# Row-to-tile mapping made contiguous per partition across all DRAM views and the dense fallback, with start-up waits on ScalarE and VectorE moved later

A Trainium2 kernel in raw Bass, reviewed for correctness before it was run.

## The reference

~~~python
import numpy as np
import jax
import jax.numpy as jnp
def _softmax(x, axis=-1):
    return jax.nn.softmax(x, axis=axis)
def _gelu(x):
    return jax.nn.gelu(x, approximate=True)
def _silu(x):
    return jax.nn.silu(x)
def _sigmoid(x):
    return jax.nn.sigmoid(x)
def _layernorm(x, axis=-1, eps=1e-5):
    m = jnp.mean(x, axis=axis, keepdims=True)
    v = jnp.var(x, axis=axis, keepdims=True)
    return (x - m) / jnp.sqrt(v + eps)
def _scatter_add(tgt, idx, src, axis=0):
    return tgt.at[idx].add(src)
def _segment_sum(src, seg, n):
    return jax.ops.segment_sum(src, seg, n)
kernel_name = 'mk_adj_preln_d1_adj_256_ce24c2'
def setup_inputs(seed: int = 0):
    np.random.seed(seed)
    _w = jnp.asarray
    def _rec_inputs():
        import jax
        import jax.numpy as jnp
        _gk = jax.random.key(seed)
        x = -0.000929 + 1 * jax.random.normal(jax.random.fold_in(_gk, 1), (8192, 256), jnp.float32)
        _a = jax.random.bernoulli(jax.random.fold_in(_gk, 2), 0.000488281, (8192, 8192))
        adj = _a.astype(jnp.int32)
        return x, adj
    x, adj = _rec_inputs()
    def _L0_gnn_setup():
        import jax, jax.numpy as jnp
        import numpy as np
        N, IN_F, H, D = (4096, 256, 4, 64)
        NEG_SLOPE = 0.2
        key = jax.random.key(seed)
        ks = jax.random.split(key, 8)
        s_w = 1.0 / np.sqrt(H * D)
        s_u = 1.0
        return {'inputs': jax.random.normal(ks[0], (N, IN_F), jnp.float32), 'adj_mat': jax.random.randint(ks[1], (N, N), 0, 2, jnp.int32), 'weight': jax.random.normal(ks[2], (IN_F, H * D), jnp.float32) * s_w, 'weight_u': jax.random.normal(ks[3], (H, D, 1), jnp.float32) * s_u, 'weight_v': jax.random.normal(ks[4], (H, D, 1), jnp.float32) * s_u, 'bias': jax.random.normal(ks[5], (1, H * D), jnp.float32) * s_w, 'proj_w': jax.random.normal(ks[6], (H * D, IN_F), jnp.float32) * (1.0 / np.sqrt(IN_F)), 'proj_b': jax.random.normal(ks[7], (H * D,), jnp.float32) * (1.0 / np.sqrt(IN_F))}
    _L0_gnn_all = _L0_gnn_setup()
    _L0_gnn_in = {k: v for k, v in _L0_gnn_all.items() if k in ('weight', 'weight_u', 'weight_v', 'bias', 'proj_w', 'proj_b', )}
    del _L0_gnn_all
    return {
        "x": x,
        "adj": adj,
        "L0_gnn_weight": _L0_gnn_in["weight"],
        "L0_gnn_weight_u": _L0_gnn_in["weight_u"],
        "L0_gnn_weight_v": _L0_gnn_in["weight_v"],
        "L0_gnn_bias": _L0_gnn_in["bias"],
        "L0_gnn_proj_w": _L0_gnn_in["proj_w"],
        "L0_gnn_proj_b": _L0_gnn_in["proj_b"],
    }
def reference(x, adj, L0_gnn_weight, L0_gnn_weight_u, L0_gnn_weight_v, L0_gnn_bias, L0_gnn_proj_w, L0_gnn_proj_b):
    import jax
    import jax.numpy as jnp
    def _L0_gnn_ref(inputs, adj_mat, weight, weight_u, weight_v, bias, proj_w, proj_b):
        import jax, jax.numpy as jnp
        import numpy as np
        N, IN_F, H, D = (4096, 256, 4, 64)
        NEG_SLOPE = 0.2
        support = (inputs @ weight).reshape(-1, H, D).transpose(1, 0, 2)
        f1 = jnp.einsum('hnd,hd->hn', support, weight_u[..., 0])[:, None, :]
        f2 = jnp.einsum('hnd,hd->hn', support, weight_v[..., 0])[:, :, None]
        scores = jax.nn.leaky_relu(f1 + f2, NEG_SLOPE)
        masked = scores * adj_mat.astype(scores.dtype)
        mask = masked != 0
        neg_inf = jnp.asarray(-jnp.inf, masked.dtype)
        m = jnp.max(jnp.where(mask, masked, neg_inf), axis=2, keepdims=True)
        m = jnp.where(jnp.isfinite(m), m, jnp.zeros_like(m))
        e = jnp.where(mask, jnp.exp(masked - m), jnp.zeros_like(masked))
        denom = e.sum(axis=2, keepdims=True)
        attn = jnp.where(denom > 0, e / jnp.where(denom > 0, denom, 1.0), jnp.zeros_like(e))
        out = jnp.einsum('hnm,hmd->hnd', attn, support)
        out = out.transpose(1, 0, 2).reshape(-1, H * D)
        out = out + bias
        out = out + inputs @ proj_w.T + proj_b
        return out
    h = jnp.maximum(_layernorm(x, axis=-1), 0.0)
    x = x + _L0_gnn_ref(h, adj, L0_gnn_weight, L0_gnn_weight_u, L0_gnn_weight_v, L0_gnn_bias, L0_gnn_proj_w, L0_gnn_proj_b)
    return x
_drawn_inputs = setup_inputs
def setup_inputs(seed=0):
    import zlib
    import numpy as np
    out = dict(_drawn_inputs(seed))
    spreads = {}
    factors = {}
    for name, (base, spread) in spreads.items():
        noise = np.random.default_rng([zlib.crc32(name.encode()), seed]).standard_normal(out[name].shape)
        drawn = base * np.exp(spread * noise) if base else spread * noise
        out[name] = jnp.asarray(drawn.astype(out[name].dtype))
    for name, factor in factors.items():
        out[name] = (out[name] * factor).astype(out[name].dtype)
    return out
~~~

## The kernel before

This version passed the check below.

Parts that the change does not touch are left out, as marked.

~~~python
from contextlib import ExitStack
import concourse.bass as bass
from concourse import mybir
ALU = mybir.AluOpType
ACT = mybir.ActivationFunctionType
F32 = mybir.dt.float32
BF16 = mybir.dt.bfloat16
I32 = mybir.dt.int32
U32 = mybir.dt.uint32
AX_X = mybir.AxisListType.X
P = 128
SLOTS = 16
OWN = 5
SPILL = SLOTS - OWN
BLOCKS = OWN + 1
BITS = 8
LOAD = 4
UNITS = 4
HELD = 6
GS = 2
ALONE = 4
RING = 3
FIRST = 16
LAST = 16383
NEG = -1e30
SLOPE = 0.2
EPS = 1e-5
# ... lines 28 to 34 left out
def gat_kernel(nc, x, adj, weight, weight_u, weight_v, bias, proj_wT, proj_b, out):
    N, D = x.shape
    H, HD = weight_u.shape[0], weight_u.shape[1]
    HF = H * HD
    KC = D // P
    TILES = N // P
    WORDS = N // BITS
    UT = BITS // UNITS
    BANKS = WORDS // 512
    CANDS = 64
    SEG = WORDS // (CANDS // 8)
    ROW = HF + H
    LOADS = TILES // LOAD
    assert 2 * N - 1 == LAST and LOADS == FIRST
    groups = [(t, GS) for t in range(0, TILES - ALONE, GS)] + [(t, 1) for t in range(TILES - ALONE, TILES)]
    G = len(groups)
# ... lines 51 to 58 left out
    REC = R_F1 + H
    SENT = R_F1 - OWN
    E_OFF, E_ROW, E_F2 = R_OFF - OWN, R_ROW - OWN, R_F2 - OWN
    with ExitStack() as ctx:
        def sb(name, shape, dt=F32):
            return ctx.enter_context(nc.sbuf_tensor(name, shape, dt))
        def ps(name, shape):
            return ctx.enter_context(nc.psum_tensor(name, shape, F32))
        def sem(name):
            return ctx.enter_context(nc.semaphore(name))
        table = nc.dram_tensor("support_table", (N, ROW), F32, kind="Internal").ap()
# ... lines 70 to 75 left out
        WIDE = RING * GS * BLOCKS * ROW
        att = sb("att", [P, WIDE])
        gathered = att[:, :].rearrange("p (r b k c) -> p r b k c", r=RING, b=GS, k=BLOCKS)
        XN = 2 * LOAD * D
        x_in = att[:, 0:XN].rearrange("p (b i d) -> p b i d", b=2, i=LOAD)
        xhat = att[:, XN:2 * XN].rearrange("p (b i d) -> p b i d", b=2, i=LOAD)
        SN = 2 * 2 * LOAD * ROW
        stage = att[:, 2 * XN:2 * XN + SN].rearrange("p (b h i c) -> p b h i c", b=2, h=2, i=LOAD)
        assert 2 * XN + SN <= WIDE
        uv_tmp = out_tile[:].rearrange("p (q c) d -> p q c d", q=2)
        ident = sb("ident", [P, P])
        ones_f = sb("ones_f", [P, 1])
# ... lines 88 to 90 left out
        w_all = sb("w_all", [P, KC, 2, ROW])
        uv_row = sb("uv_row", [P, 2, HF])
        bias_row = sb("bias_row", [P, HF])
        projb_row = sb("projb_row", [P, HF])
        eps_col = sb("eps_col", [P, 1])
        pack_w = sb("pack_w", [P, BITS, P], BF16)
# ... lines 97 to 120 left out
        held = sb("held", [P, GS, SPILL])
        slot_pen = sb("slot_pen", [P, RING, GS, SPILL])
        mid = sb("mid", [P, GS])
        reach = sb("reach", [P, GS])
        distance = sb("distance", [P, GS, P])
        onehot = sb("onehot", [P, 2, GS, P])
        onehotT = sb("onehotT", [P, RING, GS, P])
        edge_rec = sb("edge_rec", [P, 2, GS, SENT])
        edge_slot = sb("edge_slot", [P, GS])
        slot_hot = sb("slot_hot", [P, 2, GS, SPILL])
        slot_nbr = sb("slot_nbr", [P, GS, SPILL])
        edge_nbr = sb("edge_nbr", [P, GS])
        idx = sb("idx", [P, RING, GS, BLOCKS], U32)
        score = sb("score", [P, GS, BLOCKS, H])
        void = sb("void", [P, GS, BLOCKS, H])
# ... lines 136 to 162 left out
        s_dve_const = sem("dve_constants")
        s_x_in = [sem(f"x_in{b}") for b in range(2)]
        s_stats = sem("mean_var_ready")
        s_std = sem("std_ready")
        s_xhat = sem("xhat_ready")
        s_xT = sem("xT_ready")
        s_hT = sem("hT_ready")
        s_proj = sem("projected")
        s_staged = sem("staged")
        s_basev = sem("base_partial")
        s_based = sem("base_ready")
        s_rows_out = [sem(f"table_rows_out{b}") for b in range(2)]
        s_adj_in = [sem(f"adj_in{b}") for b in range(HELD)]
        s_adj_used = sem("adj_used")
        s_words_seen = sem("words_seen")
# ... lines 178 to 189 left out
        s_idx_spill = sem("spill_indices_ready")
        s_gather = [sem(f"rows_gathered{b}") for b in range(RING)]
        s_score = sem("slot_scores_ready")
        s_row = sem("row_scores_ready")
# ... lines 194 to 199 left out
        s_out = sem("out_ready")
        s_stored = [sem(f"out_stored{b}") for b in range(4)]
        s_check = sem("check_ready")
        s_missed = sem("missed_summed")
        s_flag = sem("flag_ready")
        s_gate_dve = sem("gate_dve")
        d_init = sem("dense_tile_ready")
        d_adj_in = sem("dense_adj_in")
        d_diag = sem("dense_f1_diagonal")
        d_f1 = sem("dense_f1_spread")
        d_chain = [sem("dense_max_chain"), sem("dense_sum_chain")]
        d_shift = sem("dense_shifted")
        d_exp = sem("dense_exp")
        d_expT = sem("dense_exp_transposed")
        d_expT_sb = sem("dense_exp_transposed_in_sbuf")
        d_sup_in = sem("dense_support_in")
        d_part = sem("dense_partial_product")
        d_acc = sem("dense_accumulated")
        d_tail = sem("dense_tail_chain")
        d_out = sem("dense_out_ready")
        d_stored = sem("dense_out_stored")
        adj_low = adj_raw[:].rearrange("p u s e -> p (u s e)").bitcast(mybir.dt.float8e4).rearrange(
            "p (u s e o) -> p u s e o", u=HELD, s=UT, o=4)[:, :, :, :, 0]
        dn_adj = adj_raw[:, 0:UNITS].rearrange("p u s e -> p (u s e)")
        dn_adjf = att[:, 0:P]
        dn_diag, dn_s, dn_zero, dn_e, dn_eT = (
            att[:, P + q * H * P:P + (q + 1) * H * P].rearrange("p (h m) -> p h m", h=H) for q in range(5))
        dn_rest = att[:, P + 5 * H * P:]
        dn_acc = dn_rest[:, 0:HF]
        dn_sup = dn_rest[:, HF:2 * HF]
        dn_max, dn_part, dn_ref, dn_den, dn_rden = (
            dn_rest[:, 2 * HF + q * H:2 * HF + (q + 1) * H] for q in range(5))
        dn_ones = dn_rest[:, 3 * HF:3 * HF + P]
        ps_f1 = ps_words0[:, 0:H * P].rearrange("p (h m) -> p h m", h=H)
        ps_eT = ps_words0[:, 512:512 + H * P].rearrange("p (h m) -> p h m", h=H)
        adj_v = adj.rearrange("(T p) (u e) -> T u p e", p=P, u=UNITS)
        x_v = x.rearrange("(g i p) d -> g p i d", i=LOAD, p=P)
        table_v = table.rearrange("(g i p) d -> g p i d", i=LOAD, p=P)
        out_v = out.rearrange("(t p) d -> t p d", p=P)
        adj_rows = adj.rearrange("(t p) m -> t p m", p=P)
        table_rows = table[:, 0:HF].rearrange("(t p) d -> t p d", p=P)
        POOL_CONSTS = 18
        W_LOADS = 2 * KC + 4
        block = ctx.enter_context(nc.Block())
        @block.sync
        def _(sp):
            def load_x(g):
                if g >= 2:
                    sp.wait_ge(s_xhat, LOAD * (g - 1))
                    sp.wait_ge(s_basev, LOAD * (g - 1))
                sp.dma_start(x_in[:, g % 2], x_v[g]).then_inc(s_x_in[g % 2], 16)
            def load_adj(t):
                for u in range(UNITS):
                    n = UNITS * t + u
                    if n >= HELD:
                        sp.wait_ge(s_adj_used, n - HELD + 1)
                    sp.dma_start(adj_raw[:, n % HELD].rearrange("p s e -> p (s e)"), adj_v[t, u]).then_inc(s_adj_in[n % HELD], 16)
            load_x(0)
            for dst, src in ((uv_row[:, 0, :], weight_u.rearrange("h d o -> o (h d)")),
                             (uv_row[:, 1, :], weight_v.rearrange("h d o -> o (h d)")),
                             (bias_row[:, :], bias),
                             (projb_row[:, :], proj_b.rearrange("(o d) -> o d", o=1))):
                sp.dma_start(dst, src.to_broadcast([P, HF])).then_inc(s_w_in, 16)
            for c in range(KC):
                sp.dma_start(w_all[:, c, 0, 0:HF], proj_wT[c * P:(c + 1) * P, :]).then_inc(s_w_in, 16)
                sp.dma_start(w_all[:, c, 1, 0:HF], weight[c * P:(c + 1) * P, :]).then_inc(s_w_in, 16)
            load_adj(0)
            load_x(1)
            load_adj(1)
            for g in range(2, LOADS):
                load_adj(g)
                load_x(g)
            for t in range(LOADS, TILES):
                load_adj(t)
            for b in range(4):
                sp.wait_ge(s_stored[b], 16 * (TILES // 4))
            sp.wait_ge(s_flag, 1)
            with sp.If(sp.value_load(flag[0:1, 0:1], min_val=0, max_val=1) > 0):
                with sp.Fori(0, TILES) as i:
                    sp.wait_ge(d_init, i + 1)
                    sp.dma_start(dn_adj, adj_rows[i]).then_inc(d_adj_in, 16)
                    with sp.Fori(0, TILES) as c:
                        sp.wait_ge(d_acc, TILES * i + c + i + 1)
                        sp.dma_start(dn_sup, table_rows[c]).then_inc(d_sup_in, 16)
                    sp.wait_ge(d_out, i + 1)
                    sp.dma_start(out_v[i], out_tile[:, 0, :]).then_inc(d_stored, 16)
                sp.wait_ge(d_stored, 16 * TILES)
        @block.tensor
        def _(pe):
            def transposes(t):
                pe.wait_ge(s_xhat, t + 1)
                if t >= 2:
                    pe.wait_ge(s_hT, t - 1)
                for c in range(KC):
                    mm = nc.tensor.transpose(ps_t[t % 2][:, c * P:(c + 1) * P],
                                             xhat[:, t // LOAD % 2, t % LOAD, c * P:(c + 1) * P], ident[:])
                mm.then_inc(s_xT, 1)
            def project(t):
                pe.wait_ge(s_hT, t + 1)
                if t >= 2:
                    pe.wait_ge(s_staged, t - 1)
# ... lines 301 to 313 left out
            def pack_unit(t, u):
                n = UNITS * t + u
                pe.wait_ge(s_adj_in[n % HELD], 16 * (n // HELD + 1))
                for s in range(UT):
                    for k in range(BANKS):
                        mm = nc.tensor.matmul(ps_words[buffer_of(t)][:, k * 512:(k + 1) * 512],
                                              pack_w[:, u * UT + s, :], adj_low[:, n % HELD, s, k * 512:(k + 1) * 512],
                                              start=False, stop=(u == UNITS - 1 and s == UT - 1))
                mm.then_inc(s_adj_used, 1)
            pe.wait_ge(s_pool_const, POOL_CONSTS)
            pe.wait_ge(s_dve_const, 9)
            pack_places(0)
            for u in range(UNITS):
                pack_unit(0, u)
            pe.wait_ge(s_w_in, 16 * W_LOADS)
            pe.wait_ge(s_uv, 2 * KC)
            for g in range(LOADS):
                for q in range(LOAD + 1):
                    if q < LOAD:
# ... lines 333 to 355 left out
            def row_scores(g):
                pe.wait_ge(s_score, g + 1)
                for b in range(groups[g][1]):
                    mm = nc.tensor.matmul(ps_row[:, b].rearrange("p k h -> p (k h)"), onehotT[:, g % RING, b],
                                          score_slot[:, b].rearrange("p k h -> p (k h)"), start=True, stop=True)
                mm.then_inc(s_row, 1)
# ... lines 362 to 366 left out
            def aggregate(g, b):
# ... lines 368 to 371 left out
                for k in range(BLOCKS):
                    mm = nc.tensor.matmul(ps_agg[:, b, 0:ROW], ident[:] if k < OWN else onehotT[:, g % RING, b],
                                          gathered[:, g % RING, b, k], start=(k == 0), stop=(k == BLOCKS - 1))
                mm.then_inc(s_agg, 1)
            pe.wait_ge(s_staged, TILES)
            for g in range(G + 2):
# ... lines 378 to 380 left out
                for t in new[0:1]:
                    pack_places(t)
                    for u in range(UNITS // 2):
                        pack_unit(t, u)
                if g >= 2:
# ... lines 386 to 390 left out
                for t in new[0:1]:
                    for u in range(UNITS // 2, UNITS):
                        pack_unit(t, u)
                if 0 < g <= G:
# ... lines 395 to 398 left out
                for t in new[1:]:
                    pack_places(t)
                    for u in range(UNITS):
                        pack_unit(t, u)
                if g == G + 1:
# ... lines 404 to 407 left out
            pe.wait_ge(s_flag, 1)
            with pe.If(pe.value_load(flag[0:1, 0:1], min_val=0, max_val=1) > 0):
                def spread_f1(n):
                    pe.wait_ge(d_diag, n + 1)
                    nc.tensor.matmul(ps_f1, dn_ones, dn_diag, start=True, stop=True).then_inc(d_f1, 1)
                with pe.Fori(0, TILES) as i:
                    with pe.Fori(0, TILES) as c:
                        spread_f1(2 * TILES * i + c)
                    with pe.Fori(0, TILES) as c:
                        spread_f1(2 * TILES * i + TILES + c)
                        pe.wait_ge(d_exp, TILES * i + c + 1)
                        for h in range(H):
                            mm = nc.tensor.transpose(ps_eT[:, h, :], dn_e[:, h, :], ident[:])
                        mm.then_inc(d_expT, 1)
                        pe.wait_ge(d_sup_in, 16 * (TILES * i + c + 1))
                        pe.wait_ge(d_expT_sb, TILES * i + c + 1)
                        for h in range(H):
                            mm = nc.tensor.matmul(ps_agg[:, 0, h * HD:(h + 1) * HD], dn_eT[:, h, :],
                                                  dn_sup[:, h * HD:(h + 1) * HD], start=True, stop=True)
                        mm.then_inc(d_part, 1)
        @block.scalar
        def _(act):
            step = Steps(s_act)
            def deviation(g):
                act.wait_ge(s_stats, g + 1)
                nc.scalar.activation(std[:], mean_var[:, :, 1], ACT.Sqrt, bias=eps_col[:, 0:1]).then_inc(s_std, 1)
            def transposed(t):
                act.wait_ge(s_xT, t + 1)
                if t >= 2:
                    act.wait_ge(s_proj, t - 1)
                nc.scalar.activation(hT[:, t % 2, :], ps_t[t % 2][:, 0:KC * P], ACT.Relu).then_inc(s_hT, 1)
            def staged(t):
                act.wait_ge(s_proj, t + 1)
                nc.scalar.activation(stage[:, t // LOAD % 2, :, t % LOAD, :], ps_proj[t % 2][:, :, 0:ROW],
                                     ACT.Copy).then_inc(s_staged, 1)
            act.wait_ge(s_dve_const, 9)
            deviation(0)
            for g in range(LOADS):
                for q in range(LOAD + 1):
                    if q < LOAD:
                        transposed(LOAD * g + q)
                    if q == 1 and g >= 2:
                        act.wait_ge(s_based, LOAD * (g - 1))
                        act.wait_ge(s_rows_out[g % 2], 16 * (g // 2))
                    if q > 0:
                        staged(LOAD * g + q - 1)
                    if q == 2 and g + 1 < LOADS:
                        deviation(g + 1)
                act.wait_ge(s_staged, LOAD * (g + 1))
                act.dma_start(table_v[g], stage[:, g % 2, 1]).then_inc(s_rows_out[g % 2], 16)
            def clear(g):
                size = groups[g][1]
                if g >= RING:
                    last, n = groups[g - RING]
                    act.wait_ge(s_agg, last + n)
                nc.scalar.activation(gathered[:, g % RING, 0:size, :, HF:],
                                     row_no[:, 0:size * BLOCKS * H].rearrange("p (b k h) -> p b k h", b=size, k=BLOCKS),
                                     ACT.Copy, scale=0.0, bias=NEG).then_inc(s_cleared, 1)
            def distances(g):
                first, size = groups[g]
                act.wait_ge(s_spilled, g + 1)
                if g > 0:
                    act.wait_ge(s_onehot, g)
                nc.scalar.activation(reach[:, 0:size], spilled[:, first:first + size], ACT.Square, scale=0.5)
                nc.scalar.activation(slot_pen[:, g % RING, 0:size], held[:, 0:size], ACT.Copy, scale=-NEG,
                                     bias=NEG).then_inc(s_slot_pen, 1)
                act.wait_ge(s_offset, g + 1)
                n = step(nc.scalar.activation(mid[:, 0:size], ps_list[:, GS:GS + size], ACT.Copy))
                nc.scalar.activation(record[:, first:first + size, R_OFF], ps_list[:, 0:size],
                                     ACT.Copy).then_inc(s_filed, 1)
                act.wait_ge(s_act, n)
                for b in range(size):
                    last = nc.scalar.activation(distance[:, b], edge_odd[:], ACT.Square, scale=0.5,
                                                bias=mid[:, b:b + 1])
                last.then_inc(s_distance, 1)
            def record_edges(g):
                size = groups[g][1]
                act.wait_ge(s_rec, g + 1)
                if g >= 2:
                    act.wait_ge(s_score, g - 1)
                nc.scalar.activation(edge_rec[:, g % 2, 0:size], ps_rec[:, 0:size], ACT.Copy).then_inc(s_rec_sb, 1)
            def exponential(g):
                size = groups[g][1]
                act.wait_ge(s_shifted, g + 1)
                for b in range(size):
                    last = nc.scalar.activation(gathered[:, g % RING, b, :, HF:], shifted[:, b], ACT.Exp)
                last.then_inc(s_exp, 1)
            def store_out(g):
                first, size = groups[g]
                for t in range(first, first + size):
                    act.wait_ge(s_out, t + 1)
                    act.dma_start(out_v[t], out_tile[:, t % 4, :]).then_inc(s_stored[t % 4], 16)
            for b in range(2):
                act.wait_ge(s_rows_out[b], 16 * (LOADS // 2))
            act.wait_ge(s_xhat, TILES)
            act.wait_ge(s_xT, TILES)
            act.wait_ge(s_based, TILES)
            for g in range(RING):
                clear(g)
            distances(0)
            for g in range(G + 2):
                if g < G:
                    record_edges(g)
                if 0 < g <= G:
                    exponential(g - 1)
                if RING <= g + 1 < G:
                    clear(g + 1)
                if g >= 2:
                    store_out(g - 2)
                if g + 1 < G:
                    distances(g + 1)
            act.wait_ge(s_flag, 1)
            with act.If(act.value_load(flag[0:1, 0:1], min_val=0, max_val=1) > 0):
                with act.Fori(0, TILES * TILES) as n:
                    act.wait_ge(d_shift, n + 1)
                    nc.scalar.activation(dn_e, dn_s, ACT.Exp).then_inc(d_exp, 1)
                    act.wait_ge(d_expT, n + 1)
                    nc.scalar.activation(dn_eT, ps_eT, ACT.Copy).then_inc(d_expT_sb, 1)
        @block.gpsimd
        def _(pool):
# ... lines 528 to 554 left out
            for t in range(TILES):
                g, q = t // LOAD, t % LOAD
                if q == 0:
                    pool.wait_ge(s_x_in[g % 2], 16 * (g // 2 + 1))
                pool.tensor_tensor(base[:, t], x_in[:, g % 2, q, :], bias_row[:], ALU.add).then_inc(s_basev, 1)
                pool.wait_ge(s_staged, t + 1)
                pool.tensor_copy(record[:, t, R_F2:].rearrange("p (a h) -> p a h", a=2), stage[:, g % 2, :, q, HF:])
                pool.wait_ge(s_basev, t + 1)
                pool.tensor_tensor(base[:, t], base[:, t], stage[:, g % 2, 0, q, 0:HF], ALU.add).then_inc(s_based, 1)
            for b in range(2):
                pool.wait_ge(s_rows_out[b], 16 * (LOADS // 2))
            def gather(g, b, k):
                pool.indirect_dma_start(gathered[:, g % RING, b, k, :], None, table,
                                        bass.IndirectOffsetOnAxis(idx[:, g % RING, b, k:k + 1], 0),
                                        bounds_check=N - 1, oob_is_err=False).then_inc(s_gather[g % RING], 16)
            def gather_own(g):
                pool.wait_ge(s_idx_own, g + 1)
# ... lines 572 to 583 left out
        def _(dve):
# ... lines 585 to 605 left out
            for q in range(2):
                for c in range(KC):
                    v.tensor_tensor(uv_tmp[:, q, c], w_all[:, c, 1, 0:HF], uv_row[:, q, :],
                                    ALU.mult).then_inc(s_uv_mul, 1)
            dve.wait_ge(s_uv_mul, 2 * KC)
            for q in range(2):
                for c in range(KC):
                    v.tensor_reduce(w_all[:, c, 1 - q, HF:], uv_tmp[:, q, c].rearrange("p (h d) -> p h d", h=H), AX_X,
                                    ALU.add).then_inc(s_uv, 1)
            const(v.tensor_copy(missed[:, 3:4], ones_f[:]))
            assert const.n == 9
            def pick_words(t, at):
                ps = ps_words[buffer_of(t)]
                dve.wait_ge(s_adj_used, UNITS * (t + 1))
                for s in range(CANDS // 8):
                    last = v.max(cand[:, s * 8:(s + 1) * 8], ps[:, s * SEG:(s + 1) * SEG])
# ... lines 622 to 627 left out
            def split_words(first, size, n):
# ... lines 629 to 645 left out
                return n
            for g in range(LOADS):
                dve.wait_ge(s_x_in[g % 2], 16 * (g // 2 + 1))
                if g > 0:
                    dve.wait_ge(s_std, g)
                for q in range(LOAD):
                    last = v.bn_stats(stats[:, q, :], x_in[:, g % 2, q, :])
                after(step(last))
                for q in range(LOAD):
# ... lines 655 to 659 left out
                if g >= 2:
                    dve.wait_ge(s_xT, LOAD * (g - 1))
                for q in range(LOAD):
                    v.tensor_scalar(xhat[:, g % 2, q, :], x_in[:, g % 2, q, :], mean_var[:, q, 0:1],
                                    rstd[:, q:q + 1], ALU.subtract, ALU.mult).then_inc(s_xhat, 1)
                picked = split_words(g, 1, pick_words(g, 0))
            def list_own(g):
# ... lines 667 to 671 left out
                n = step(v.tensor_single_scalar(held[:, 0:size], nbr[:, :, OWN:], 0.0, ALU.is_gt))
                if g >= RING:
                    dve.wait_ge(s_gather[g % RING], 16 * gathers[g - RING])
                v.tensor_scalar(idx[:, g % RING, 0:size, 0:OWN], nbr[:, :, 0:OWN], -1.0, float(LAST), ALU.mult,
                                ALU.add).then_inc(s_idx_own, 1)
                after(n)
                with nc.allow_low_precision(reason="counts up to 11 are exact"):
                    v.tensor_reduce(spilled[:, first:first + size], held[:, 0:size], AX_X,
                                    ALU.add).then_inc(s_spilled, 1)
# ... lines 681 to 686 left out
            def list_spill(g):
# ... lines 688 to 697 left out
                after(step(v.tensor_reduce(edge_nbr[:, 0:size], slot_nbr[:, 0:size], AX_X, ALU.add)))
                v.tensor_scalar(idx[:, g % RING, 0:size, OWN], edge_nbr[:, 0:size], -1.0, float(LAST), ALU.mult,
                                ALU.add).then_inc(s_idx_spill, 1)
                for b in range(size):
                    v.tensor_scalar(onehotT[:, g % RING, b], row_no[:], rec[:, b, E_ROW:E_ROW + 1], None, ALU.is_equal)
            def scores(g):
                first, size = groups[g]
                rows = gathered[:, g % RING, 0:size]
                sc, vd = score[:, 0:size], void[:, 0:size]
                dve.wait_ge(s_gather[g % RING], 16 * gathers[g])
                f2 = record[:, first:first + size, R_F2:R_F1]
                v.tensor_tensor(sc[:, :, 0:OWN], rows[:, :, 0:OWN, HF:],
                                f2.unsqueeze(2).to_broadcast([P, size, OWN, H]), ALU.add)
                after(step(v.tensor_tensor(sc[:, :, OWN], rows[:, :, OWN, HF:],
                                           edge_rec[:, g % 2, 0:size, E_F2:], ALU.add)))
                flat = sc.rearrange("p b k h -> p (b k h)")
# ... lines 714 to 725 left out
            def row_maximum(g):
# ... lines 727 to 729 left out
                after(step(v.tensor_tensor(row_score[:, 0:size, OWN:], ps_row[:, 0:size],
                                           slot_pen[:, g % RING, 0:size].unsqueeze(3).to_broadcast(
                                               [P, size, SPILL, H]), ALU.add)))
                after(step(v.tensor_reduce(row_max[:, 0:size], row_score[:, 0:size].rearrange("p b k h -> p b h k"),
# ... lines 734 to 747 left out
            def weigh(g):
                dve.wait_ge(s_exp, g + 1)
                for b in range(groups[g][1]):
                    rows = gathered[:, g % RING, b]
                    r = rows[:, :, 0:HF].rearrange("p k (h d) -> p k h d", h=H)
                    v.tensor_tensor(r, r, rows[:, :, HF:].unsqueeze(3).to_broadcast([P, BLOCKS, H, HD]),
                                    ALU.mult).then_inc(s_weighted, 1)
            def output(g, b):
                t = groups[g][0] + b
                dve.wait_ge(s_agg, t + 1)
                after(step(v.tensor_single_scalar(denom[:, b], ps_agg[:, b, HF:ROW], 0.5, ALU.max)))
                after(step(v.reciprocal(rdenom[:, b], denom[:, b])))
                if t >= 4:
                    dve.wait_ge(s_stored[t % 4], 16 * (t // 4))
                for h in range(H):
                    cols = slice(h * HD, (h + 1) * HD)
                    last = v.scalar_tensor_tensor(out_tile[:, t % 4, cols], ps_agg[:, b, cols], rdenom[:, b, h:h + 1],
                                                  base[:, t, cols], ALU.mult, ALU.add)
                last.then_inc(s_out, 1)
            dve.wait_ge(s_based, TILES)
            list_own(0)
            for g in range(G + 2):
                n = picked
                for at, t in enumerate(picks[g][0:1]):
                    n = pick_words(t, at)
                if g < G:
                    one_hot(g)
                if 0 < g <= G:
                    scores(g - 1)
                if g < G:
                    list_spill(g)
                if 0 < g <= G:
                    row_maximum(g - 1)
                if g >= 2:
                    output(g - 2, 0)
                for at, t in enumerate(picks[g][1:]):
                    n = pick_words(t, at + 1)
                if 0 < g <= G:
                    shift(g - 1)
                if picks[g]:
                    picked = split_words(picks[g][0], len(picks[g]), n)
# ... lines 789 to 796 left out
                    after(picked)
                    v.tensor_reduce(missed[:, 0:1], record[:, :, SLOTS - 1], AX_X, ALU.max)
                    after(step(v.tensor_reduce(missed[:, 1:2], seg_top[:], AX_X, ALU.max)))
                    after(step(v.tensor_single_scalar(missed[:, 1:2], missed[:, 1:2], float(WORDS), ALU.is_ge)))
                    v.tensor_tensor(missed[:, 2:3], missed[:, 1:2], missed[:, 0:1], ALU.add).then_inc(s_check, 1)
            dve.wait_ge(s_missed, 1)
            v.tensor_single_scalar(verdict[:, 0:1], ps_list[0:1, 0:1], 0.0, ALU.not_equal)
            after(step(v.tensor_reduce(verdict[:, 1:2], ps_list[0:1, 64:64 + TILES], AX_X, ALU.max)))
            after(step(v.tensor_single_scalar(verdict[:, 2:3], verdict[:, 1:2], float(P), ALU.is_gt)))
            v.tensor_tensor(flag[:], verdict[:, 0:1], verdict[:, 2:3], ALU.max).then_inc(s_flag, 1)
            dve.wait_ge(s_flag, 1)
            with dve.If(dve.value_load(flag[0:1, 0:1], min_val=0, max_val=1) > 0):
                LINKS = [8, 8]
                def dense_scores(i, c, second, link):
                    n = 2 * TILES * i + TILES * second + c
                    v.tensor_copy(dn_adjf, dn_adj[:, bass.ds(c * P, P)])
                    v.tensor_tensor(dn_diag, ident[:].unsqueeze(1).to_broadcast([P, H, P]),
                                    record[:, bass.ds(c, 1), R_F1:].rearrange("p o h -> p h o").to_broadcast([P, H, P]),
                                    ALU.mult).then_inc(d_diag, 1)
                    dve.wait_ge(d_f1, n + 1)
                    link(v.tensor_tensor(dn_s, ps_f1, record[:, bass.ds(i, 1), R_F2:R_F1].rearrange(
                        "p o h -> p h o").to_broadcast([P, H, P]), ALU.add))
                    link(v.scalar_tensor_tensor(dn_s, dn_s, SLOPE, dn_s, ALU.mult, ALU.max))
                    link(v.tensor_tensor(dn_s, dn_s, dn_adjf.unsqueeze(1).to_broadcast([P, H, P]), ALU.mult))
                    link(v.tensor_scalar(dn_zero, dn_s, 0.0, NEG, ALU.is_equal, ALU.mult))
                    link(v.tensor_tensor(dn_s, dn_s, dn_zero, ALU.add))
                def chain(at, second):
                    n = [0]
                    def link(ins):
                        n[0] += 1
                        ins.then_inc(d_chain[second], 1)
                        dve.wait_ge(d_chain[second], LINKS[second] * at + n[0])
                    return n, link
                with dve.Fori(0, TILES) as i:
                    v.memset(dn_acc, 0.0).then_inc(d_tail, 1)
                    v.memset(dn_den, 0.0).then_inc(d_tail, 1)
                    v.memset(dn_max, NEG).then_inc(d_tail, 1)
                    v.memset(dn_ones, 1.0).then_inc(d_tail, 1)
                    dve.wait_ge(d_tail, 7 * i + 4)
                    dve.sem_inc(d_init)
                    dve.sem_inc(d_acc)
                    dve.wait_ge(d_adj_in, 16 * (i + 1))
                    dve.sem_inc(s_gate_dve)
                    with dve.Fori(0, TILES) as c:
                        n, link = chain(TILES * i + c, 0)
                        dense_scores(i, c, 0, link)
                        link(v.tensor_reduce(dn_part, dn_s, AX_X, ALU.max))
                        link(v.tensor_tensor(dn_max, dn_max, dn_part, ALU.max))
                        link(v.scalar_tensor_tensor(dn_ref, dn_max, 0.1 * NEG, dn_max, ALU.is_gt, ALU.mult))
                        assert n[0] == LINKS[0]
                    with dve.Fori(0, TILES) as c:
                        at = TILES * i + c
                        n, link = chain(at, 1)
                        dense_scores(i, c, 1, link)
                        v.tensor_tensor(dn_s, dn_s, dn_ref.unsqueeze(2).to_broadcast([P, H, P]),
                                        ALU.subtract).then_inc(d_shift, 1)
                        dve.wait_ge(d_exp, at + 1)
                        link(v.tensor_reduce(dn_part, dn_e, AX_X, ALU.add))
                        link(v.tensor_tensor(dn_den, dn_den, dn_part, ALU.add))
                        dve.wait_ge(d_part, at + 1)
                        link(v.tensor_tensor(dn_acc, dn_acc, ps_agg[:, 0, 0:HF], ALU.add))
                        assert n[0] == LINKS[1]
                        dve.sem_inc(d_acc)
                    v.tensor_single_scalar(dn_den, dn_den, 0.5, ALU.max).then_inc(d_tail, 1)
                    dve.wait_ge(d_tail, 7 * i + 5)
                    v.reciprocal(dn_rden, dn_den).then_inc(d_tail, 1)
                    dve.wait_ge(d_tail, 7 * i + 6)
                    v.tensor_tensor(dn_acc.rearrange("p (h d) -> p h d", h=H), dn_acc.rearrange("p (h d) -> p h d", h=H),
                                    dn_rden.unsqueeze(2).to_broadcast([P, H, HD]), ALU.mult).then_inc(d_tail, 1)
                    dve.wait_ge(d_tail, 7 * i + 7)
                    v.tensor_tensor(out_tile[:, 0, :], dn_acc,
                                    base[:, bass.ds(i, 1), :].rearrange("p o d -> p (o d)"), ALU.add).then_inc(d_out, 1)
                    dve.wait_ge(d_stored, 16 * (i + 1))
def kernel(x, adj, L0_gnn_weight, L0_gnn_weight_u, L0_gnn_weight_v, L0_gnn_bias, L0_gnn_proj_w, L0_gnn_proj_b):
    import numpy as _np
    import concourse.bacc as _bacc
    from concourse import mybir as _mybir
    from concourse.bass_utils import run_bass_kernel_spmd as _run
    nc = _bacc.Bacc("TRN2", target_bir_lowering=False, num_devices=1)
    given = {"x": x, "adj": adj, "weight": L0_gnn_weight, "weight_u": L0_gnn_weight_u,
             "weight_v": L0_gnn_weight_v, "bias": L0_gnn_bias,
             "proj_wT": _np.asarray(L0_gnn_proj_w).T, "proj_b": L0_gnn_proj_b}
    arrays, args = {}, []
    for name, a in given.items():
        a = _np.ascontiguousarray(a)
        arrays[f"in_{name}"] = a
        args.append(nc.dram_tensor(f"in_{name}", a.shape, _mybir.dt.from_np(a.dtype), kind="ExternalInput").ap())
    out = nc.dram_tensor("out", tuple(x.shape), F32, kind="ExternalOutput").ap()
# ... lines 885 to 888 left out
~~~

## The change

The change assigns four consecutive DRAM rows to each partition, so tile `t = (g, i)` holds rows `512g + 4p + i`. Each partition's part of an `x` load or a support-table store then becomes one long contiguous run. Adjacency loads, output stores and the dense fallback follow the same mapping, and the fallback permutes each adjacency row's columns once into tile order, as bf16. ScalarE and VectorE also start the first group's listing, offsets and edge records before the projection phase has fully drained, and wait for that drain only where its data or its reused buffer is needed.

~~~diff
--- before.py
+++ after.py
@@ -220,8 +220,9 @@
         d_stored = sem("dense_out_stored")
         adj_low = adj_raw[:].rearrange("p u s e -> p (u s e)").bitcast(mybir.dt.float8e4).rearrange(
             "p (u s e o) -> p u s e o", u=HELD, s=UT, o=4)[:, :, :, :, 0]
         dn_adj = adj_raw[:, 0:UNITS].rearrange("p u s e -> p (u s e)")
+        dn_adjp = adj_raw[:, UNITS:HELD].rearrange("p u s e -> p (u s e)").bitcast(BF16)[:, 0:N]
         dn_adjf = att[:, 0:P]
         dn_diag, dn_s, dn_zero, dn_e, dn_eT = (
             att[:, P + q * H * P:P + (q + 1) * H * P].rearrange("p (h m) -> p h m", h=H) for q in range(5))
         dn_rest = att[:, P + 5 * H * P:]
@@ -231,14 +232,14 @@
             dn_rest[:, 2 * HF + q * H:2 * HF + (q + 1) * H] for q in range(5))
         dn_ones = dn_rest[:, 3 * HF:3 * HF + P]
         ps_f1 = ps_words0[:, 0:H * P].rearrange("p (h m) -> p h m", h=H)
         ps_eT = ps_words0[:, 512:512 + H * P].rearrange("p (h m) -> p h m", h=H)
-        adj_v = adj.rearrange("(T p) (u e) -> T u p e", p=P, u=UNITS)
-        x_v = x.rearrange("(g i p) d -> g p i d", i=LOAD, p=P)
-        table_v = table.rearrange("(g i p) d -> g p i d", i=LOAD, p=P)
-        out_v = out.rearrange("(t p) d -> t p d", p=P)
-        adj_rows = adj.rearrange("(t p) m -> t p m", p=P)
-        table_rows = table[:, 0:HF].rearrange("(t p) d -> t p d", p=P)
+        adj_v = adj.rearrange("(g p i) (u e) -> g i u p e", i=LOAD, p=P, u=UNITS)
+        x_v = x.rearrange("(g p i) d -> g p (i d)", i=LOAD, p=P)
+        table_v = table.rearrange("(g p i) d -> g p (i d)", i=LOAD, p=P)
+        out_v = out.rearrange("(g p i) d -> g i p d", i=LOAD, p=P)
+        adj_rows = adj.rearrange("(g p i) m -> g i p m", i=LOAD, p=P)
+        table_rows = table[:, 0:HF].rearrange("(g p i) d -> g i p d", i=LOAD, p=P)
         POOL_CONSTS = 18
         W_LOADS = 2 * KC + 4
         block = ctx.enter_context(nc.Block())
         @block.sync
@@ -246,15 +247,16 @@
             def load_x(g):
                 if g >= 2:
                     sp.wait_ge(s_xhat, LOAD * (g - 1))
                     sp.wait_ge(s_basev, LOAD * (g - 1))
-                sp.dma_start(x_in[:, g % 2], x_v[g]).then_inc(s_x_in[g % 2], 16)
+                sp.dma_start(x_in[:, g % 2].rearrange("p i d -> p (i d)"), x_v[g]).then_inc(s_x_in[g % 2], 16)
             def load_adj(t):
                 for u in range(UNITS):
                     n = UNITS * t + u
                     if n >= HELD:
                         sp.wait_ge(s_adj_used, n - HELD + 1)
-                    sp.dma_start(adj_raw[:, n % HELD].rearrange("p s e -> p (s e)"), adj_v[t, u]).then_inc(s_adj_in[n % HELD], 16)
+                    sp.dma_start(adj_raw[:, n % HELD].rearrange("p s e -> p (s e)"),
+                                 adj_v[t // LOAD, t % LOAD, u]).then_inc(s_adj_in[n % HELD], 16)
             load_x(0)
             for dst, src in ((uv_row[:, 0, :], weight_u.rearrange("h d o -> o (h d)")),
                              (uv_row[:, 1, :], weight_v.rearrange("h d o -> o (h d)")),
                              (bias_row[:, :], bias),
@@ -274,16 +276,20 @@
             for b in range(4):
                 sp.wait_ge(s_stored[b], 16 * (TILES // 4))
             sp.wait_ge(s_flag, 1)
             with sp.If(sp.value_load(flag[0:1, 0:1], min_val=0, max_val=1) > 0):
-                with sp.Fori(0, TILES) as i:
-                    sp.wait_ge(d_init, i + 1)
-                    sp.dma_start(dn_adj, adj_rows[i]).then_inc(d_adj_in, 16)
-                    with sp.Fori(0, TILES) as c:
-                        sp.wait_ge(d_acc, TILES * i + c + i + 1)
-                        sp.dma_start(dn_sup, table_rows[c]).then_inc(d_sup_in, 16)
-                    sp.wait_ge(d_out, i + 1)
-                    sp.dma_start(out_v[i], out_tile[:, 0, :]).then_inc(d_stored, 16)
+                with sp.Fori(0, LOADS) as gi:
+                    for qi in range(LOAD):
+                        i = LOAD * gi + qi
+                        sp.wait_ge(d_init, i + 1)
+                        sp.dma_start(dn_adj, adj_rows[gi, qi]).then_inc(d_adj_in, 16)
+                        with sp.Fori(0, LOADS) as gc:
+                            for qc in range(LOAD):
+                                c = LOAD * gc + qc
+                                sp.wait_ge(d_acc, TILES * i + c + i + 1)
+                                sp.dma_start(dn_sup, table_rows[gc, qc]).then_inc(d_sup_in, 16)
+                        sp.wait_ge(d_out, i + 1)
+                        sp.dma_start(out_v[gi, qi], out_tile[:, 0, :]).then_inc(d_stored, 16)
                 sp.wait_ge(d_stored, 16 * TILES)
         @block.tensor
         def _(pe):
             def transposes(t):
@@ -453,9 +459,9 @@
                         staged(LOAD * g + q - 1)
                     if q == 2 and g + 1 < LOADS:
                         deviation(g + 1)
                 act.wait_ge(s_staged, LOAD * (g + 1))
-                act.dma_start(table_v[g], stage[:, g % 2, 1]).then_inc(s_rows_out[g % 2], 16)
+                act.dma_start(table_v[g], stage[:, g % 2, 1].rearrange("p i c -> p (i c)")).then_inc(s_rows_out[g % 2], 16)
             def clear(g):
                 size = groups[g][1]
                 if g >= RING:
                     last, n = groups[g - RING]
@@ -495,20 +501,21 @@
             def store_out(g):
                 first, size = groups[g]
                 for t in range(first, first + size):
                     act.wait_ge(s_out, t + 1)
-                    act.dma_start(out_v[t], out_tile[:, t % 4, :]).then_inc(s_stored[t % 4], 16)
-            for b in range(2):
-                act.wait_ge(s_rows_out[b], 16 * (LOADS // 2))
-            act.wait_ge(s_xhat, TILES)
-            act.wait_ge(s_xT, TILES)
-            act.wait_ge(s_based, TILES)
-            for g in range(RING):
-                clear(g)
+                    act.dma_start(out_v[t // LOAD, t % LOAD], out_tile[:, t % 4, :]).then_inc(s_stored[t % 4], 16)
             distances(0)
             for g in range(G + 2):
                 if g < G:
                     record_edges(g)
+                if g == 0:
+                    for b in range(2):
+                        act.wait_ge(s_rows_out[b], 16 * (LOADS // 2))
+                    act.wait_ge(s_xhat, TILES)
+                    act.wait_ge(s_xT, TILES)
+                    act.wait_ge(s_based, TILES)
+                    for q in range(RING):
+                        clear(q)
                 if 0 < g <= G:
                     exponential(g - 1)
                 if RING <= g + 1 < G:
                     clear(g + 1)
@@ -763,14 +770,15 @@
                     cols = slice(h * HD, (h + 1) * HD)
                     last = v.scalar_tensor_tensor(out_tile[:, t % 4, cols], ps_agg[:, b, cols], rdenom[:, b, h:h + 1],
                                                   base[:, t, cols], ALU.mult, ALU.add)
                 last.then_inc(s_out, 1)
-            dve.wait_ge(s_based, TILES)
             list_own(0)
             for g in range(G + 2):
                 n = picked
                 for at, t in enumerate(picks[g][0:1]):
                     n = pick_words(t, at)
+                if g == 0:
+                    dve.wait_ge(s_based, TILES)
                 if g < G:
                     one_hot(g)
                 if 0 < g <= G:
                     scores(g - 1)
@@ -808,9 +816,9 @@
             with dve.If(dve.value_load(flag[0:1, 0:1], min_val=0, max_val=1) > 0):
                 LINKS = [8, 8]
                 def dense_scores(i, c, second, link):
                     n = 2 * TILES * i + TILES * second + c
-                    v.tensor_copy(dn_adjf, dn_adj[:, bass.ds(c * P, P)])
+                    v.tensor_copy(dn_adjf, dn_adjp[:, bass.ds(c * P, P)])
                     v.tensor_tensor(dn_diag, ident[:].unsqueeze(1).to_broadcast([P, H, P]),
                                     record[:, bass.ds(c, 1), R_F1:].rearrange("p o h -> p h o").to_broadcast([P, H, P]),
                                     ALU.mult).then_inc(d_diag, 1)
                     dve.wait_ge(d_f1, n + 1)
@@ -831,12 +839,15 @@
                     v.memset(dn_acc, 0.0).then_inc(d_tail, 1)
                     v.memset(dn_den, 0.0).then_inc(d_tail, 1)
                     v.memset(dn_max, NEG).then_inc(d_tail, 1)
                     v.memset(dn_ones, 1.0).then_inc(d_tail, 1)
-                    dve.wait_ge(d_tail, 7 * i + 4)
+                    dve.wait_ge(d_tail, 8 * i + 4)
                     dve.sem_inc(d_init)
                     dve.sem_inc(d_acc)
                     dve.wait_ge(d_adj_in, 16 * (i + 1))
+                    v.tensor_copy(dn_adjp.rearrange("p (g i m) -> p g i m", i=LOAD, m=P),
+                                  dn_adj.rearrange("p (g m i) -> p g i m", i=LOAD, m=P)).then_inc(d_tail, 1)
+                    dve.wait_ge(d_tail, 8 * i + 5)
                     dve.sem_inc(s_gate_dve)
                     with dve.Fori(0, TILES) as c:
                         n, link = chain(TILES * i + c, 0)
                         dense_scores(i, c, 0, link)
@@ -857,14 +868,14 @@
                         link(v.tensor_tensor(dn_acc, dn_acc, ps_agg[:, 0, 0:HF], ALU.add))
                         assert n[0] == LINKS[1]
                         dve.sem_inc(d_acc)
                     v.tensor_single_scalar(dn_den, dn_den, 0.5, ALU.max).then_inc(d_tail, 1)
-                    dve.wait_ge(d_tail, 7 * i + 5)
+                    dve.wait_ge(d_tail, 8 * i + 6)
                     v.reciprocal(dn_rden, dn_den).then_inc(d_tail, 1)
-                    dve.wait_ge(d_tail, 7 * i + 6)
+                    dve.wait_ge(d_tail, 8 * i + 7)
                     v.tensor_tensor(dn_acc.rearrange("p (h d) -> p h d", h=H), dn_acc.rearrange("p (h d) -> p h d", h=H),
                                     dn_rden.unsqueeze(2).to_broadcast([P, H, HD]), ALU.mult).then_inc(d_tail, 1)
-                    dve.wait_ge(d_tail, 7 * i + 7)
+                    dve.wait_ge(d_tail, 8 * i + 8)
                     v.tensor_tensor(out_tile[:, 0, :], dn_acc,
                                     base[:, bass.ds(i, 1), :].rearrange("p o d -> p (o d)"), ALU.add).then_inc(d_out, 1)
                     dve.wait_ge(d_stored, 16 * (i + 1))
 def kernel(x, adj, L0_gnn_weight, L0_gnn_weight_u, L0_gnn_weight_v, L0_gnn_bias, L0_gnn_proj_w, L0_gnn_proj_b):
~~~

## The check

The check is the build for the chip, then a run in the instruction-level simulator with its race detector on. The run must end, and the outputs must be finite and agree with the reference within bounds. The ways it can end:

A. it passes
B. a data race: two accesses to the same memory (SBUF, PSUM or DRAM) that nothing orders, a PSUM bank conflict among them
C. a semaphore race: a wait that different increments can meet, or an increment or clear that is not ordered with a wait and can change what the wait sees
D. deadlock or hang: instructions wait on each other for ever, whether the build finds the cycle, the simulator stops, or the run times out
E. NaN or inf turns up in an output or on the way
F. wrong values: finite, but they differ from the reference by more than the check allows
G. a read of memory that was never written or still holds another tile's data, or an access out of bounds
H. the build refuses the kernel: no space, an operand or instruction that the hardware rules do not allow, or a check of the builder such as low-precision accumulation
I. the chip stops the program with an error

## The review, before the run

**Row mapping, main path.** `x_v[g]` gives partition p rows `512g+4p+0..3`, and `x_in[p, i]` receives row `512g+4p+i`. `adj_v[t // LOAD, t % LOAD, u]` and `out_v[t // LOAD, t % LOAD]` name the same row. `table_v[g]` stores `stage[:, g % 2, 1]` so that the DRAM table keeps natural row order. Gather indices are adjacency column numbers, which are also natural, so they still hit the right rows. The slot and spill logic shown works within a row or on partition numbers inside a tile.

**Shapes.** `(i d)` merges with strides 256 and 1, and `(i c)` with 260 and 1. Each is contiguous on both sides of its DMA.

**ScalarE waits moved (least trusted).** `distances(0)` and `record_edges(0)` now run before the waits on `s_rows_out`, `s_xhat`, `s_xT` and `s_based`.
- They write `reach`, `slot_pen`, `mid`, `distance`, `record[..., R_OFF]` and `edge_rec`. None of these lies in `att`, which overlays `x_in`, `xhat` and `stage`.
- The first ScalarE write into `gathered` is `clear(q)`, still behind all four waits.
- `edge_odd` appears to be a GpSimd constant, and ScalarE never waits on `s_pool_const`. The read follows `act.wait_ge(s_offset, g + 1)`, and TensorE passed `pe.wait_ge(s_pool_const, POOL_CONSTS)` before any matmul, so the order holds transitively.
- The `R_OFF` write touches tiles 0 and 1. GpSimd writes other columns of `record`, and ScalarE already waited for `s_based >= 56` at g = 15, so those two tiles are finished.

**Deadlock.** `distances(0)` needs `s_spilled` from VectorE's `list_own(0)`, whose visible code waits on nothing from ScalarE's clears. It also needs `s_offset` from TensorE, which needs `s_staged >= 64`, already issued by ScalarE. `record_edges(0)` needs `s_rec`, hence `one_hot(0)`, hence `s_distance` and `s_based >= 64`. GpSimd reaches 64 without waiting for any clear. The clears follow, then the gathers. The wait on `s_cleared` is in lines not shown. The old gathers already needed one, since `s_idx_own` did not order group 0's gathers after `clear(0)`; its natural place is `gather_own`. If it were in `list_own`, a cycle would appear, which is the residual risk.

**VectorE wait moved.** `list_own(0)` reads neighbour columns that VectorE wrote and writes `held`, `idx` and `spilled`. `pick_words` reads `ps_words` behind `s_adj_used`. Neither needs f1, f2 or `base`. The wait precedes `one_hot(0)`, so a record matmul behind `s_onehot` sees the f2 copied by GpSimd. An early `s_idx_own` is harmless, because GpSimd finishes its own loop and both `s_rows_out` waits first.

**PSUM.** TensorE still waits for `s_staged >= TILES` before second-phase writes. In `distances`, ScalarE reads `ps_list` only after `s_offset`. The pairing with VectorE's word picks is as before.

**Dense fallback.** `adj_raw[:, 4:6]` is 2 × 2048 int32, or 16384 bytes, which is exactly 8192 bf16.
- Position `(g, i, m)` receives column `512g + 4m + i`. Slice `c*P` therefore matches `record[:, c]` and `table_rows[gc, qc]`. Values 0 and 1 are exact in bf16.
- The copy has three free dimensions, as does `weigh`.
- `d_tail` now gets 4 + 1 + 3 = 8 per trip, and the waits are 8i+4 to 8i+8.
- The next `dn_adj` load waits for `d_init`, after the copy's own `d_tail` wait. `dn_adjp` is read and rewritten only by VectorE.
- `d_acc` waits keep `65i + c + 1` with the unrolled indices. Register expressions multiplied by constants were already used.
- With mean degree 4 and an expected spill near 52 against 128 per tile, this branch is unlikely to run on the given data.

**DRAM output.** Tiles of one `g` now interleave 1 KiB rows at 4 KiB pitch and are stored without mutual order. The bytes are disjoint, so only a bounding-box detector would object.

**Numerics.** Per-row arithmetic is unchanged; only row placement moves.

A 0.86, B 0.04, C 0.01, D 0.03, E 0.005, F 0.02, G 0.01, H 0.02, I 0.005

Forecast: A

## The result

The version passed the check. It also gave the right result on a Trainium2 chip.

## Which parts matter

Each of these was run through the same check:

- the change without its part at lines 250 to 256 (from `sp.dma_start(x_in[:, g % 2], x_v[g]).then_inc(s_x_in[g % 2], 16)`) of the kernel before: was refused by the build ("AssertionError: in_.size() = 1048576, out.size() = 262144 in_.shape = (4, 128, 2048), out.shape = (128, 2048) /   line 895, in kernel: gat_kernel(nc, *args, out) /   line 245, in gat_kernel: @block.sync")
- the change without its part at lines 278 to 506 (from `with sp.Fori(0, TILES) as i:`) of the kernel before: was refused by the build ("IndexError: For AP AP { tensor: Py(0x7fb377309a80), offset: Int(0), ap: BoxedI64Pairs([[4194304, 16], [8192, 4], [32768, 128], [1, 8192]]), const_val: None, runtime_checks: RuntimeChecks(None), dep_tracking_offset: None }, index RuntimeValue(val=RegisterHandles(handles=(RegisterHandle(name="SP_SP___fori_626_i_snap_629", engine=SP),)), min_val=0, max_val=63, guaranteed_mod_val=0, out_of_modulus=1) for dimension 0 may be out of range [0, 16): dim is bounded by [0, 63]. This range may be overly conservative - you can refine it with nc.s_assert_within/ge/le(")
- the change without its part at lines 835 to 866 (from `dve.wait_ge(d_tail, 7 * i + 4)`) of the kernel before: passed the check

## Why

The passing result rests on two things: every row view of DRAM that the main path uses moves to one row mapping, and the waits that moved still stand before the accesses they guard.

**One mapping everywhere.** `x_v`, `adj_v`, `table_v`, `out_v`, `adj_rows` and `table_rows` all split rows as `(g p i)`. Partition p of tile (g, i) therefore holds row 512g + 4p + i on load, store and adjacency alike. Gather indices are adjacency column numbers, so the table must stay in natural order. `act.dma_start(table_v[g], stage[:, g % 2, 1].rearrange("p i c -> p (i c)"))` keeps it so. Had `table_v` alone stayed on `(g i p)`, row 512g + 4p + i would land at 512g + 128i + p, giving finite wrong values (not run).

The runs show that some half-conversions cannot pass silently.
- Old `adj_v[t, u]` indexing gives shape (4, 128, 2048) against (128, 2048), and the build refuses it.
- The old loop index, bounded by [0, 63], is refused on a first dimension of 16.

In the first of these runs, `load_x(0)` stands earlier in sync's code and pairs two equal-sized but differently shaped operands. The reported error was the adjacency one, so the builder accepted that pair; a size check cannot catch a wrong order within equal sizes.

**The aliased buffer `att`.** `x_in` takes columns 0 to 2047, `xhat` 2048 to 4095 and `stage` 4096 to 8255. One ring slot of `gathered` is 2 · 6 · 260 = 3120 columns. `clear(0)` thus falls on `x_in` and `xhat`, `clear(1)` on `xhat` and `stage`, and `clear(2)` on `stage`. All three still follow the waits on `s_rows_out`, `s_xhat`, `s_xT` and `s_based`. On ScalarE only `distances(0)` and `record_edges(0)` moved ahead of them, and they write no part of `att`. Leaving the clears ahead of those waits would race with the projection phase (not run).

**Order between engines.** In ScalarE's code, `distances(0)` stands first, then `record_edges(0)`, then the waits on those four names, then the clears. `distances(0)` waits on `s_spilled`, which VectorE's `list_own(0)` raises. VectorE now runs that before `dve.wait_ge(s_based, TILES)`, and GpSimd reaches 64 without needing a clear. A wait on `s_cleared` inside `list_own`, ahead of its `s_spilled` increment, would have closed a cycle: `list_own(0)` would wait for a clear that stands behind `distances(0)`, which waits for `list_own(0)`. The run ended, so no such cycle exists.

**Reads of f1 and f2.** The moved VectorE wait stands before `one_hot(0)`. In the lines shown, `list_own(0)` reads `nbr` and `held` and no f1, f2 or `base`. An early `s_idx_own` is harmless, because GpSimd finishes its loop and both `s_rows_out` waits before any gather.

**Dense fallback.** Leaving out the permuting copy and the new `d_tail` counts also passed. In that run the increments and waits return to a consistent 7 per trip. `dn_adjp` then still holds raw int32 adjacency words from slots 4 and 5, read as bf16. Executing the branch would very probably have given wrong output, so the check's inputs appear not to take it.

By reading, the branch's changed sizes, indices and counts agree. Two slots are 16384 bytes, or 8192 bf16. Position (g, i, m) receives column 512g + 4m + i. `d_tail` rises 4 + 1 + 3 = 8 per trip against waits up to 8i + 8.

**Not settled.** No run shows the fallback computing anything. The moved waits were never tested apart from the index changes, and no timing is shown.

## On a chip

The version also gave the right result on a Trainium2 chip, so the chip run agrees with the simulator's pass for the path these inputs take. The dense branch remains open on the chip as well, if the chip run used the same inputs; this rests on the code and on the passing run without the permuting copy, and nothing shown exercises that branch.

## The review in hindsight

The review was right. The deciding step was placing the clears: "The first ScalarE write into `gathered` is `clear(q)`, still behind all four waits." With that, the early ScalarE work touches no bytes of `att`.

Its deadlock walk was also sound. It named an arrangement that would form a cycle, a wait on `s_cleared` in `list_own`, and correctly treated it as unlikely.

Its remark that the fallback "is unlikely to run on the given data" fits the run without the permuting copy, which passed. That makes its index and `d_tail` arithmetic for the branch the main evidence for it, beyond the fact that it builds. The review could have said outright that a pass on inputs that do not take that branch would prove nothing about its results.

## What to carry to other kernels

When a row mapping changes, list every view of each DRAM tensor and follow one row number through load, store, index and fallback. The build caught a wrong size and an out-of-range index here, but equal sizes in a different order can pass the build unnoticed.
When a wait moves later, list what now runs before it and check that none of it reads data the wait guarded and, with column numbers, that none of it writes storage still in use under another name; then walk the waits again for a cycle.
Code behind a runtime flag may be built and never run: a pass that survives the removal of part of that code is no evidence that the part computes the right thing.
